# Modulated multi-head attention followed by a two-layer windowed-attention feed-forward stack

A Trainium2 kernel in raw Bass, and a series of changes to it. Each change is traced through the code, then its result is given.

The kernel runs a modulated attention stage over eight batches and then a two-layer stack with windowed attention and a gated feed-forward part. The second stage works on two streams, X and Y, each with its own dictionary of SBUF buffers and semaphores and its own half of the PSUM banks. `rounds` walks an order string on each engine: in round `n` a word such as `finY:2` runs step `fin` of stream Y for unit `n - 2`, and a unit is one layer of one 128-row tile. PE, Activation, DVE and Pool each follow their own string in program order, and SP moves tiles in and out. Nothing orders the engines against each other except semaphore counts, written as a fixed number of increments per unit, tile or batch.

## The inputs

The reference program's inputs, by name, type and shape:

~~~text
L0_attn_x: float32 [8, 1024, 256]
L0_attn_Wa: float32 [256, 16]
L0_attn_ba: float32 [16]
L0_attn_We: float32 [256, 16]
L0_attn_be: float32 [16]
L0_attn_Wi: float32 [256, 256]
L0_attn_Wo: float32 [256, 256]
L0_attn_Wv: float32 [256, 256]
L0_attn_Wout: float32 [256, 256]
L0_attn_chi: float32 [16]
L0_attn_beta_p: float32 [16]
L0_attn_iv_p: float32 [16]
L0_attn_ov_p: float32 [16]
L0_ffn_wqkv: float32 [2, 256, 1536]
L0_ffn_q_scale: float32 [2, 64]
L0_ffn_k_scale: float32 [2, 64]
L0_ffn_wo: float32 [2, 512, 256]
L0_ffn_ln_g: float32 [2, 256]
L0_ffn_ln_b: float32 [2, 256]
L0_ffn_w1: float32 [2, 256, 1364]
L0_ffn_b1: float32 [2, 1364]
L0_ffn_w2: float32 [2, 682, 256]
L0_ffn_b2: float32 [2, 256]
L0_c: float32 [8, 256]
L0_wmod: float32 [256, 1536]
~~~

## The kernel

This version passes the check below. Parts that the changes do not touch are left out, as marked.

~~~python
from contextlib import ExitStack
import numpy as np
import concourse.bass as bass
from concourse import mybir
F32 = mybir.dt.float32
BF16 = mybir.dt.bfloat16
ALU = mybir.AluOpType
ACT = mybir.ActivationFunctionType
AX = mybir.AxisListType
P = 128
B, T, D = 8, 1024, 256
NT = T // P
DC = D // P
HALF = 512
NH = T // HALF
H, DH = 16, 16
G = 4
NG = H // G
PART = 3
PAIRS_Q = (0, 0, 0, 1, 1, 2)
PAIRS_K = (0, 1, 2, 0, 1, 0)
KS = DH * len(PAIRS_Q)
NU = NG * NH
TU = G * NT // NH
MU = TU * NH
BLOCKS = 8
LN1_ALL = 2 + NT
AHEAD = MU + 19
NE = NU * NT
ACC, RING = 4, 5
STACK_IN = 16 * 2 * len(PAIRS_Q)
VW = 32
NEA = 2 * H
PAIRS = B // 2
LAYERS, LH, LD = 2, 8, 64
INNER = LH * LD
HID = 682
FW = 114
FC = -(-HID // FW)
FR = HID - (FC - 1) * FW
LN_EPS = 1e-5
MASKED = -1e25
FREE = 1
SET_SILU, SET_ANGLE, SET_MOD, SET_ALL, ID_ALL = 3, 7, 23, 37, 8
def build(nc, x, Wa, ba, We, be, Wi, Wo, Wv, Wout, Wout_sw, head_vec, sgn, wqkv, q_scale, k_scale,
          wo, ln_g, ln_b, w1, b1, w2, b2, c, wmod, rope, mask, out):
    mod_d = nc.dram_tensor("mod_d", (B, 6 * D), F32, kind="Internal").ap()
    tab_d = nc.dram_tensor("tab_d", (NT, P, LAYERS * 4 * LD), F32, kind="Internal").ap()
    x1_d = nc.dram_tensor("x1_d", (B, T, D), F32, kind="Internal").ap()
    parts_d = nc.dram_tensor("parts_d", (2, PART, D, T), BF16, kind="Internal").ap()
    ctx = ExitStack()
    with ctx:
        def sem(name):
            return ctx.enter_context(nc.semaphore(name))
        def res(name, shape, dt=F32):
            return ctx.enter_context(nc.sbuf_tensor(name, shape, dt))
# ... lines 57 to 73 left out
        def nested(stack):
            return lambda name, shape, dt=F32: stack.enter_context(nc.sbuf_tensor(name, shape, dt))
# ... lines 76 to 119 left out
        with ExitStack() as scope:
# ... lines 121 to 127 left out
            S = [dict(
# ... lines 129 to 153 left out
        psum = ctx.enter_context(nc.psum_tensor("psum", [P, 8, HALF], F32))
        def bank_bf16(k):
            return psum[:, k, :].bitcast(BF16)
# ... lines 157 to 214 left out
        X, Y = S
        UNITS = PAIRS * NT * LAYERS
        def rounds(order, do):
            steps = [(step[:-1], int(lag)) for step, lag in (word.split(":") for word in order.split())]
            names = [word.split(":")[0][-1] for word in order.split()]
            for n in range(-1, UNITS + 2):
                for (step, lag), name in zip(steps, names):
                    if 0 <= n - lag < UNITS:
                        do(step, X if name == "X" else Y, n - lag)
        def unit(n):
            l, it = n % LAYERS, n // LAYERS
            return l, it, it // NT, it % NT
        def score_place(h):
            return (2, 0)[h // 4] + h % 2, h // 2 % 2 * 2 * P, slice(h % 2 * LD, (h % 2 + 1) * LD)
        P_BANK = (2, 3, 0, 1)
        G_BANK = (3, 1, 0)
        def is_window(t, n):
            return isinstance(t, int) and t == n
# ... lines 233 to 250 left out
        def bank(at):
            return RING + at % 3
        def absent(kind, n, first, last):
            if first and (kind in ("cvT", "out") or (kind, n) == ("heads", -1)):
                return True
            return last and (kind in ("hT", "proj", "v") or (kind, n) == ("maxima", NU) or (kind == "score" and n >= NU * MU))
        def periods(eng, batch):
            for b in range(B):
                batch(b, b == 0, b == B - 1)
# ... lines 260 to 262 left out
        def _(sp):
            def load(dst, src):
                loads[0] += 1
                sp.dma_start(dst, src).then_inc(s_wts, 16)
            def load_f(dst, src):
                loads[1] += 1
                sp.dma_start(dst, src).then_inc(s_wf, 16)
            def x_load(dst, b):
                return sp.dma_start(dst[:].unsqueeze(1), x.rearrange("b (t p) d -> p b t d", p=P)[:, bass.ds(b, 1)])
# ... lines 272 to 294 left out
            def modulation(b):
                sp.dma_start(modA[:].rearrange("p a d -> p (a d)"),
                             md[bass.ds(b * (6 * D), 2 * D)].partition_broadcast(P)).then_inc(s_mod_in, 16)
            def gate(b, prev):
                if prev:
                    sp.wait_ge(s_wga, b)
                    sp.nop(nofuse=True)
                sp.dma_start(gA[:], md[bass.ds(b * (6 * D) + 2 * D, D)].partition_broadcast(P)).then_inc(s_gA_in, 16)
# ... lines 303 to 315 left out
            def next_x(b):
                sp.wait_ge(s_hn, b * 2)
                sp.nop(nofuse=True)
                modulation(b)
                sp.wait_ge(s_hT_ps, b * 4)
                sp.nop(nofuse=True)
                x_load(hn, b).then_inc(s_x_in, 16)
            def stacks_landed(b):
                for k in range(2):
                    sp.wait_ge(s_stack_in[k], b * (STACK_IN * 2) + STACK_IN * 2)
                    sp.nop(nofuse=True)
            def split_out(b, blocks):
                for n in blocks:
                    sp.wait_ge(s_part, b * (2 * BLOCKS) + (2 * n + 2))
                    sp.nop(nofuse=True)
                    qk, m, h = n // 4, (n // 2) % 2, n % 2
                    sp.dma_start(parts_d[qk, :, m * P:(m + 1) * P, h * HALF:(h + 1) * HALF]
                                 .rearrange("a p t -> p a t"), parts[:, n % 4]).then_inc(s_parts_out[n % 4], 16)
            def split_landed(b):
                for k in range(4):
                    sp.wait_ge(s_parts_out[k], FREE + b * 32 + 32)
                    sp.nop(nofuse=True)
            def stacks(b, g, prev=True):
# ... lines 339 to 350 left out
            def maxima_in(b, u):
                sp.wait_ge(s_mrow, b * NU + u + 1)
                sp.nop(nofuse=True)
                for s in range(PART):
                    sp.dma_start(
                        stack[KS + s:KS + s + 1, (u // 2) % 2, 0, u % 2].rearrange("o h (a q) -> o (h a) q", q=P),
                        mrow[s * TU:(s + 1) * TU, u % 2, :]
                    ).then_inc(s_m_in[u % 2], 16)
            def x_in(b, prev=True):
                if prev:
                    sp.wait_ge(s_x1_out, b * 16)
                    sp.nop(nofuse=True)
                x_load(xr, b).then_inc(s_xr_in, 16)
            def x1_out(b):
                sp.wait_ge(s_x1, FREE + b * 4 + 4)
                sp.nop(nofuse=True)
                sp.dma_start(x1_d.rearrange("b (t p) d -> p b t d", p=P)[:, bass.ds(b, 1)], xr[:].unsqueeze(1)).then_inc(s_x1_out, 16)
# ... lines 368 to 429 left out
            def tables(it):
                if it > 1:
                    for w in S:
                        for name in ("s_rope0", "s_rope1"):
                            sp.wait_ge(w[name], (it - 1) * LAYERS * 4)
                            sp.nop(nofuse=True)
                sp.dma_start(tab[:, it % 2].rearrange("p l a d -> p (l a d)"),
                             tab_d[it % NT]).then_inc(s_tab_in[it % 2], 16)
            def store(w, s, i, t, it):
                sp.wait_ge(w["s_oo"], it * 2 + 2)
                sp.nop(nofuse=True)
                sp.dma_start(out.rearrange("(i j) (t p) d -> i j t p d", j=2, p=P)[bass.ds(i, 1), s, bass.ds(t, 1)]
                             .rearrange("o q p d -> p (o q d)"), w["o"][:]).then_inc(w["s_out"], 16)
            pair_in(0, False)
            tables(0)
# ... lines 445 to 466 left out
            for w in S:
                sp.wait_ge(w["s_out"], FREE + 16 * PAIRS * NT)
                sp.nop(nofuse=True)
        @block.tensor
        def _(pe):
# ... lines 472 to 481 left out
            def taken(b, kind, n):
# ... lines 483 to 496 left out
                else:
                    pe.wait_ge(s_x1, b * 4 + (FREE + n + 1 - 4))
            def bank_free(b, at, first, last):
                at -= 3
                while at >= 0 and absent(*ring[at], first, last):
                    at -= 3
                taken(b, *(ring[at] if at >= 0 else ("score", AHEAD + at)))
            def hT_group(b, c, to):
                k, hf = c // 2, c % 2
                if c == 0:
                    pe.wait_ge(s_hn, b * 2 + 2)
                for t in range(4):
                    mm = pe.transpose(psum[:, to, t * P:(t + 1) * P], hn[:, 4 * hf + t, k * P:(k + 1) * P], ident[:])
                mm.then_inc(s_hT_ps, 1)
# ... lines 511 to 518 left out
            def v_tile(t, to):
                for k in range(DC):
                    mm = pe.matmul(psum[:, to, 0:D + NEA], hT[:, k, t * P:(t + 1) * P], wvea[:, k, :],
                                   start=(k == 0), stop=(k == DC - 1))
                mm.then_inc(s_v_ps, 1)
            def score(b, q, to):
                u, m, kh = q // MU, (q % MU) // NH, q % NH
                g, h, a = u // 2, m // (NT // NH), m % (NT // NH)
                if q % (2 * MU) == 0:
                    pe.wait_ge(s_stack_in[g % 2], b * (STACK_IN * 2) + STACK_IN * (g // 2 + 1))
                pe.matmul(psum[:, to, :], stack[0:KS, g % 2, 0, u % 2, h, a * P:(a + 1) * P],
                          stack[0:KS, g % 2, 1, kh, h, :], start=True, stop=True).then_inc(s_s_ps, 1)
            def maxima(b, u, to):
                pe.wait_ge(s_msplit, b * (NU * 5) + (u * 5 + 5))
                pe.nop(nofuse=True)
                pe.transpose(bank_bf16(to)[0:PART * TU, 0:P], m3[:].rearrange("p a m -> p (a m)"), identb[:]) \
                    .then_inc(s_mT_ps, 1)
            def st(b, e, pair):
                u, kc = e // NT, e % NT
                if kc == 0 and pair == 0:
                    pe.wait_ge(s_m_in[u % 2], FREE + b * (48 * NG) + 48 * (u // 2 + 1))
                if e > 0:
                    pe.wait_ge(s_exp, b * (NU * 16) + (2 * e + pair - 1))
# ... lines 542 to 556 left out
            def heads(b, u, to):
                pe.wait_ge(s_osb, b * NU + (u + 1))
                for t in range(NT // NH):
                    mm = pe.transpose(psum[:, to, t * P:(t + 1) * P], o_sb[:, t * P:(t + 1) * P], ident[:])
                mm.then_inc(s_oT_ps, 1)
            def cv_group(b, c, to):
                hf, k = c // 2, c % 2
                if c == 0:
                    pe.wait_ge(s_conv, b * NU)
                for t in range(4):
                    mm = pe.transpose(psum[:, to, t * P:(t + 1) * P], cv[:, 4 * hf + t, k * P:(k + 1) * P], ident[:])
                mm.then_inc(s_cvT_ps, 1)
# ... lines 569 to 592 left out
            def late(b, kind, n, to):
                if kind == "out":
                    out_tile(b, 2 * n + 1, to)
            def batch(b, first, last):
                def next_score(q):
                    if not absent("score", q, first, last):
                        at = place["score", q]
                        bank_free(b, at, first, last)
                        score(b, q, bank(at))
# ... lines 602 to 640 left out
            for t in range(NT):
                if t % 2 == 0 and t >= 4:
                    pe.wait_ge(s_x1, FREE + (B - 1) * 4 + t // 2 - 1)
                out_tile(B, t, bank(1 + t // 2 % 2))
            def step_pe(name, w, n):
# ... lines 646 to 648 left out
                if name == "uT":
# ... lines 650 to 652 left out
                    if n > 0:
                        pe.wait_ge(w["s_u2"], n * 2)
                    for k in range(DC):
                        mm = pe.transpose(psum[:, bk + 2, k * P:(k + 1) * P], src[:, k * P:(k + 1) * P], ident[:])
# ... lines 657 to 727 left out
                elif name == "sh":
                    pe.wait_ge(w["s_u1"], n + 1)
                    pe.matmul(psum[:, bk, 0:P], turned[:], w["u1"][:, l, own, P:D], start=(t == 0), stop=True) \
                        .then_inc(w["s_sh_ps"], 1)
# ... lines 732 to 767 left out
        def _(act):
# ... lines 769 to 775 left out
            def take_v(b, t, src, prev):
                if t == 0 and prev:
                    act.wait_ge(s_vg, b * (2 * NG))
                act.wait_ge(s_v_ps, b * NT + (t + 1))
                act.activation(vt[:, t, :], psum[:, src, 0:D], ACT.Copy).then_inc(s_v, 1)
            def high_part(b, n, src):
                act.wait_ge(s_proj, b * BLOCKS + (n + 1))
                act.wait_ge(s_parts_out[n % 4], FREE + b * 32 + 16 * (n // 4))
                act.activation(parts[:, n % 4, 0], psum[:, src, :], ACT.Copy).then_inc(s_hi, 1)
            def take_hT(b, c, src):
                k, hf = c // 2, c % 2
                act.wait_ge(s_hT_ps, b * 4 + (c + 1))
                act.activation(hT[:, k, hf * HALF:(hf + 1) * HALF], psum[:, src, :], ACT.Copy).then_inc(s_hT, 1)
            def take_cvT(b, c, src):
                act.wait_ge(s_cvT_ps, b * 4 + (c + 1 - 4))
                act.activation(cvT[:, c % 2, (c // 2) * HALF:(c // 2 + 1) * HALF], psum[:, src, :], ACT.Copy).then_inc(s_cvT, 1)
            def gates(b):
                act.wait_ge(s_z, b * NT + NT)
                act.activation(zt[:], zt[:], ACT.Exp, scale=-1.0).then_inc(s_z_exp, 1)
            def take_result(b, u):
                act.wait_ge(s_pv, b * NE + (u * NT + NT))
                if u > 0:
                    act.wait_ge(s_oT_ps, b * NU + u)
                act.activation(o_sb[:], psum[:, ACC, :], ACT.Copy).then_inc(s_osb, 1)
            def exp(b, e, pair, first):
                act.wait_ge(s_st_ps, b * (NU * 16) + (2 * e + pair + 1))
                if e >= 2 or (e > 0 and not first):
                    act.wait_ge(s_pv, b * NE + (e - 1))
                act.activation(pr[:, e % 2, 2 * pair:2 * pair + 2, :], psum[:, 2 * pair:2 * pair + 2, :],
                               ACT.Exp, scale=DH ** -0.5).then_inc(s_exp, 1)
            def batch(b, first, last):
                for e in range(NE):
                    kind, n = between.get(e, (None, 0))
                    if absent(kind, n, first, last):
                        kind = None
                    more = e + 1 < NE or not last
                    if more:
# ... lines 813 to 823 left out
                    if e % NT == NT - 1:
                        take_result(b, e // NT)
                    if e == 53 and not last:
                        gates(b + 1)
            for c in range(4):
# ... lines 829 to 839 left out
            def step_act(name, w, n):
                (l, it, i, t), bk = unit(n), w["bk"]
                own = t % 2
                g = "ab".find(name[-1])
                if name in ("sqa", "sqb"):
# ... lines 845 to 847 left out
                elif name == "vc":
                    act.wait_ge(w["s_v_ps"], n + 1)
                    act.activation(w["v"][:, l, own, :], psum[:, bk + 2, :], ACT.Copy).then_inc(w["s_vev"], 1)
                elif name in ("qca", "qcb"):
                    act.wait_ge(w[f"s_t_ps{g}"], n * 2 + 2)
                    act.activation(w["qT"][:, 2 * g:2 * g + 2, :], psum[:, bk + g, 0:2 * P].rearrange("p (m q) -> p m q", q=P),
                                   ACT.Copy).then_inc(w[f"s_qkT{g}"], 1)
                elif name in ("kca", "kcb"):
                    act.wait_ge(w[f"s_t_ps{g}"], n * 2 + 2)
                    act.activation(w["kT"][:, l, 2 * g:2 * g + 2, own * P:(own + 1) * P],
                                   psum[:, bk + g, 2 * P:4 * P].rearrange("p (m q) -> p m q", q=P), ACT.Copy) \
                        .then_inc(w[f"s_qkT{g}"], 1)
# ... lines 860 to 873 left out
                    act.activation(w["oT"][:].rearrange("p a n -> p (a n)"), psum[:, bk + 2, :], ACT.Copy).then_inc(w["s_oT"], 1)
                elif name == "hT":
                    act.wait_ge(w["s_hl_ps"], n + 1)
                    for k in range(DC):
                        act.activation(w["hlT"][:, k, :], psum[:, bk + 2, k * P:(k + 1) * P], ACT.Identity,
                                       scale=lnv[:, l, 0, k:k + 1], bias=lnv[:, l, 1, k:k + 1]).then_inc(w["s_hlT"], 1)
                elif name in ("ge0", "ge1", "ge2"):
                    j = int(name[2])
                    gl = w["pT"][:].rearrange("p h k n -> p (h k) n")
                    act.wait_ge(w["s_g_ps"], n * 3 + j + 1)
                    for m, cc in enumerate((2 * j, 2 * j + 1)):
                        rows = FW if cc < FC - 1 else FR
                        act.activation(gl[0:rows, cc, :], psum[0:rows, bk + G_BANK[j], m * P:(m + 1) * P],
                                       ACT.Gelu, bias=b1_sb[0:rows, l, 1, cc:cc + 1]).then_inc(w["s_gelu"], 1)
                else:
                    raise ValueError(name)
            act.wait_ge(s_wf, 16 * loads[1])
            act.wait_ge(s_zero, 5)
            rounds(("ge0X:1 ge1X:1 qcaY:1 kcaY:1 ge2X:1 qcbY:1 kcbY:1 e0Y:1 e1Y:1 sqaX:0 e2Y:1 e3Y:1 pc0Y:1 pc1Y:1 sqbX:0 pc2Y:1 "
                    "pc3Y:1 qcaX:0 vcX:0 kcaX:0 ocY:1 e0X:0 qcbX:0 kcbX:0 e1X:0 hTY:1 e2X:0 pc0X:0 e3X:0 pc1X:0 ge0Y:1 pc2X:0 "
                    "ge1Y:1 ge2Y:1 pc3X:0 ocX:0 sqbY:0 sqaY:0 hTX:0 vcY:0"), step_act)
        @block.vector
        def _(dve):
            chain = [0]
            def link(ins):
                chain[0] += 1
                ins.then_inc(s_set_dve, 1)
                dve.wait_ge(s_set_dve, chain[0])
            def statistics(b, t):
                if t == 0:
                    dve.wait_ge(s_x_in, b * 16 + 16)
                dve.bn_stats(st1[:, t, :], hn[:, t, :]).then_inc(s_stats1, 1)
            def moments(b):
                dve.wait_ge(s_stats1, b * (2 * NT) + NT)
                dve.nop(nofuse=True)
                for t in range(NT):
                    dve.bn_aggr(mv1[:, t, :], st1[:, t, :]).then_inc(s_stats1, 1)
# ... lines 911 to 914 left out
            dve.wait_ge(s_set_act, 1)
            link(dve.tensor_scalar(ce[:], ce[:], 1.0, None, ALU.add))
            link(dve.reciprocal(ce[:], ce[:]))
            link(dve.tensor_tensor(cT[:], cT[:], ce[:], ALU.mult))
            assert chain[0] == SET_SILU
            dve.wait_ge(s_set_act, 3)
            link(dve.tensor_scalar(he[:, 0:3], he[:, 0:3], 1.0, None, ALU.add))
            link(dve.reciprocal(he[:, 0:3], he[:, 0:3]))
            link(dve.tensor_scalar(hc[:, 2], he[:, 0], float(np.pi), None, ALU.mult))
            link(dve.tensor_scalar(hc[:, 3], hc[:, 2], -1.0, float(np.pi / 2), ALU.mult, ALU.add))
            assert chain[0] == SET_ANGLE
            link(dve.tensor_tensor(hc[:, 0], he[:, 1], he[:, 2], ALU.mult))
# ... lines 927 to 930 left out
            for n in (1, 4):
                link(dve.tensor_scalar(modsb[:, n * D:(n + 1) * D], modsb[:, n * D:(n + 1) * D], 1.0, None, ALU.add))
            for k, n in enumerate((2, 5)):
                g = modsb[:, n * D:(n + 1) * D]
                link(dve.tensor_scalar(sg[:, k], g, 0.0, 2.0, ALU.is_ge, ALU.mult))
                link(dve.tensor_scalar(sg[:, k], sg[:, k], -1.0, None, ALU.add))
                link(dve.tensor_tensor(g, g, sg[:, k], ALU.mult))
                link(dve.tensor_scalar(g, g, 0.25, None, ALU.max))
                link(dve.tensor_tensor(g, g, sg[:, k], ALU.mult))
            assert chain[0] == SET_MOD
# ... lines 941 to 943 left out
            for k in range(DC):
                link(dve.tensor_scalar(wout_sb[:, 0, k], wout_sb[:, 0, k], hc[:, 5, k:k + 1], None, ALU.mult))
                link(dve.scalar_tensor_tensor(out=wfold[:, k], in0=wout_sb[:, 1, k], scalar=hc[:, 4, k:k + 1],
                                              in1=wout_sb[:, 0, k], op0=ALU.mult, op1=ALU.add))
            for l in range(LAYERS):
                for a in range(4):
# ... lines 950 to 952 left out
            def split_block(b, n, src, prev):
                dve.wait_ge(s_hi, b * BLOCKS + (n + 1))
                if prev or n >= 2:
                    dve.wait_ge(s_part, b * (2 * BLOCKS) + (2 * n - 2))
                dve.tensor_tensor(rest[:, n % 2], psum[:, src, :], parts[:, n % 4, 0], ALU.subtract).then_inc(s_rest, 1)
            def logits(b, t, src):
                dve.wait_ge(s_v_ps, b * NT + (t + 1))
                dve.wait_ge(s_v, b * NT + (t + 1))
                dve.tensor_tensor(zt[:, t, :], psum[:, src, D:D + NEA], bias_ea[:], ALU.add).then_inc(s_z, 1)
            def gates(b):
                dve.wait_ge(s_z_exp, b + 1)
                dve.tensor_scalar(zt[:], zt[:], 1.0, None, ALU.add).then_inc(s_gate, 1)
                dve.wait_ge(s_gate, b * 3 + 1)
                dve.reciprocal(ze[:], zt[:, :, 0:H]).then_inc(s_gate, 1)
            def apertures(b):
                dve.tensor_scalar(za[:], zt[:, :, H:NEA], 1e-8, None, ALU.mult).then_inc(s_gate, 1)
            def maximum(b, q, src):
                u, m, kh = q // MU, (q % MU) // NH, q % NH
                dve.wait_ge(s_s_ps, b * (NU * MU) + (q + 1))
                dve.tensor_reduce(mx[:, u % 2, m, kh:kh + 1], psum[:, src, :], AX.X, ALU.max).then_inc(s_max, 1)
# ... lines 973 to 991 left out
            def rows(b, u, src):
                dve.wait_ge(s_mT_ps, b * NU + u + 1)
                dve.wait_ge(s_m_in[u % 2], FREE + b * (48 * NG) + 48 * (u // 2))
                dve.tensor_copy(mrow[:, u % 2, :], bank_bf16(src)[0:PART * TU, 0:P]).then_inc(s_mrow, 1)
            def normalise(b, u, src):
# ... lines 997 to 1004 left out
                dve.wait_ge(s_den, c0 + (u * 3 + 1))
                dve.tensor_tensor(den[:], ov[:, :, :, DH], den[:], ALU.add).then_inc(s_den, 1)
                dve.wait_ge(s_den, c0 + (u * 3 + 2))
                dve.reciprocal(den[:], den[:]).then_inc(s_den, 1)
# ... lines 1009 to 1012 left out
            def residual(b, j, src):
                if j == 0:
                    dve.wait_ge(s_xr_in, b * 16)
                dve.wait_ge(s_att_ps, b * 4 + (j + 1 - 4))
                dve.tensor_tensor(xr[:, 2 * j:2 * j + 2, :], psum[:, src, :].rearrange("p (t d) -> p t d", d=D),
                                  xr[:, 2 * j:2 * j + 2, :], ALU.add).then_inc(s_x1, 1)
            def batch(b, first, last):
                def next_maximum(q):
                    if not absent("score", q, first, last):
                        maximum(b, q, bank(place["score", q]))
                    u, step = (q - MU) // MU, (q - MU) % MU - 1
                    if 0 <= step < 5 and not absent("maxima", u, first, last):
                        split(b, u, step)
                for e in range(NE):
                    q0, (kind, n) = AHEAD + 4 * e, between.get(e, (None, 0))
                    if absent(kind, n, first, last):
                        kind = None
                    src = bank(place[kind, n]) if kind else None
                    next_maximum(q0)
                    if kind == "heads":
# ... lines 1033 to 1057 left out
            dve.wait_ge(s_hn, 1)
            dve.tensor_tensor(hn[:], hn[:], modA[:, 0].unsqueeze(1).broadcast_to([P, NT, D]), ALU.add).then_inc(s_hn, 1)
            dve.wait_ge(s_set_out, 16 * (1 + LAYERS))
            for n in range(BLOCKS):
# ... lines 1062 to 1077 left out
            def step_dve(name, w, n):
                (l, it, i, t), bk = unit(n), w["bk"]
                own, s = t % 2, bk // 4
                g = "ab".find(name[-1])
                flat = w["big"][:].rearrange("p h n -> p (h n)")
                x1 = xs[:, s, t, :]
                if name == "ln":
                    if l == 0:
                        if t == 0:
                            dve.wait_ge(s_xs0_in, 64 * i + 64)
                        elif t == NT - 1:
                            dve.wait_ge(s_xs_in, 64 * i + 64)
                        dve.bn_stats(w["x1n"][:], x1).then_inc(w["s_ln0_ag"], 1)
                        dve.wait_ge(w["s_ln0_ag"], it * 2 + 1)
                        dve.nop(nofuse=True)
                        dve.bn_aggr(w["mv0"][:], w["x1n"][:]).then_inc(w["s_ln0_ag"], 1)
                elif name == "le":
                    if l == 0:
                        dve.wait_ge(w["s_ln0_rs"], it * 2 + 2)
                        dve.tensor_scalar(w["u0"][:], x1, w["mv0"][:, 0:1], w["rs0"][:], ALU.subtract, ALU.mult).then_inc(w["s_ln0"], 1)
                        dve.wait_ge(w["s_ln0"], it * 3 + 1)
                        dve.tensor_tensor(w["u0"][:], w["u0"][:], modF[:, s, 1], ALU.mult).then_inc(w["s_ln0"], 1)
                        dve.wait_ge(w["s_ln0"], it * 3 + 2)
                        dve.tensor_tensor(w["u0"][:], w["u0"][:], modF[:, s, 0], ALU.add).then_inc(w["s_ln0"], 1)
                elif name == "uTc":
                    uT = w["uT"][:, l]
                    dve.wait_ge(w["s_uT_ps"], n + 1)
                    dve.tensor_copy(uT[:, P + 1:P + 2], zero[:, 0:1] if t == 0 else uT[:, 2 * P + 1:2 * P + 2]) \
                        .then_inc(w["s_uT"], 1)
                    dve.wait_ge(w["s_uT"], n * 2 + 1)
                    dve.tensor_copy(uT[:, 0:2 * (P + 2)].rearrange("p (a n) -> p a n", a=2)[:, :, 0:P],
                                    psum[:, bk + 2, 0:D].rearrange("p (a n) -> p a n", a=2)).then_inc(w["s_uT"], 1)
                elif name in ("ssa", "ssb"):
                    sq = w["pT"][:].rearrange("p h k n -> p (h k n)")[:, g * INNER:(g + 1) * INNER].rearrange("p (h d) -> p h d", d=LD)
                    dve.wait_ge(w[f"s_sq{g}"], n + 1)
                    dve.tensor_reduce(w["ss"][:, g * LH:(g + 1) * LH], sq, AX.X, ALU.add).then_inc(w[f"s_ss{g}"], 1)
                elif name in ("rota", "rotb", "rsa", "rsb"):
                    qk = psum[:, bk + g, :].rearrange("p (a h d) -> p a h d", a=2, d=LD)
                    dve.wait_ge(s_tab_in[it % 2], it // 2 * 16 + 16)
                    dve.wait_ge(w[f"s_sq{g}"], n + 1)
                    tb = tab[:, it % 2, l]
                    if name[:3] == "rot":
                        rot = flat[:, g * 2 * INNER:g * 2 * INNER + INNER].rearrange("p (a h d) -> p a h d", a=2, d=LD)
                        dve.tensor_tensor(rot, qk, tb[:, 0:2].unsqueeze(2).broadcast_to([P, 2, LH // 2, LD]), ALU.mult) \
                            .then_inc(w[f"s_rope{g}"], 1)
                    else:
                        rs = flat[:, g * 2 * INNER + INNER:(g + 1) * 2 * INNER].rearrange("p (a h d) -> p a h d", a=2, d=LD)
                        hd = LD // 2
                        for lo, hi in ((0, hd), (hd, 0)):
                            ins = dve.tensor_tensor(rs[:, :, :, lo:lo + hd], qk[:, :, :, hi:hi + hd],
                                                    tb[:, 2:4, lo:lo + hd].unsqueeze(2).broadcast_to([P, 2, LH // 2, hd]), ALU.mult)
                        ins.then_inc(w[f"s_rope{g}"], 1)
                elif name in ("ada", "adb"):
                    at = g * 2 * INNER
                    dve.wait_ge(w[f"s_rope{g}"], n * 4 + 2)
                    dve.tensor_tensor(flat[:, at:at + INNER], flat[:, at:at + INNER], flat[:, at + INNER:at + 2 * INNER], ALU.add) \
                        .then_inc(w[f"s_rope{g}"], 1)
                elif name in ("kna", "knb"):
# ... lines 1136 to 1140 left out
                elif name in ("m0", "m1"):
# ... lines 1142 to 1147 left out
                    for h in range(4 * g, 4 * g + 4):
                        at, col, _ = score_place(h)
                        q = g * LH + h % 4
                        ins = dve.tensor_tensor_reduce(out=w["big"][:, h, :], in0=psum[:, bk + at, col:col + 2 * P],
                                                       in1=maskv[:, 0 if t == 0 else 2 - own], scale=w["rn"][:, q:q + 1],
                                                       scalar=-3.4e38, op0=ALU.add, op1=ALU.max, accum_out=w["mx"][:, h:h + 1])
                    ins.then_inc(w[f"s_sm{g}"], 1)
                    dve.wait_ge(w[f"s_sm{g}"], n * 2 + 1)
                    dve.tensor_scalar(w["mx"][:, 4 * g:4 * g + 4], w["mx"][:, 4 * g:4 * g + 4], -1.0, None, ALU.mult) \
                        .then_inc(w[f"s_sm{g}"], 1)
                elif name in ("d0", "d1", "d2", "d3"):
                    m = int(name[1])
                    dve.wait_ge(w["s_exp"], n * 4 + m + 1)
                    dve.reciprocal(w["rz"][:, 2 * m:2 * m + 2], w["z"][:, 2 * m:2 * m + 2]).then_inc(w["s_pn"], 1)
                    dve.wait_ge(w["s_pn"], n * 8 + 2 * m + 1)
                    for h in (2 * m, 2 * m + 1):
                        ins = dve.tensor_scalar(w["big"][:, h, :], w["big"][:, h, :], w["rz"][:, h:h + 1], None, ALU.mult)
                    ins.then_inc(w["s_pn"], 1)
                elif name == "u1":
                    dve.wait_ge(w["s_wo_ps"], n + 1)
                    dve.tensor_tensor(w["u1"][:, l, own, :], psum[:, bk + 3, 0:D], (w["u0"] if l == 0 else w["u"])[:], ALU.add) \
                        .then_inc(w["s_u1"], 1)
                elif name == "bnu":
                    dve.wait_ge(w["s_u1"], n + 1)
                    dve.bn_stats(w["st"][:, 0, :], w["u1"][:, l, own, 0:P]).then_inc(w["s_ln_ag"], 1)
                elif name == "bns":
                    dve.wait_ge(w["s_sh_ps"], n + 1)
                    dve.bn_stats(w["st"][:, 1, :], psum[:, bk, 0:P]).then_inc(w["s_ln_ag"], 1)
                elif name == "ag":
                    dve.wait_ge(w["s_ln_ag"], n * 4 + 2)
                    dve.nop(nofuse=True)
                    dve.bn_aggr(w["mv"][:], w["st"][:].rearrange("p a n -> p (a n)")).then_inc(w["s_ln_ag"], 1)
                    dve.wait_ge(w["s_ln_ag"], n * 4 + 3)
                    dve.tensor_scalar(w["rs"][:], w["mv"][:, 1:2], LN_EPS, None, ALU.add).then_inc(w["s_ln_ag"], 1)
                elif name == "hl":
                    dve.wait_ge(w["s_ln_rs"], n + 1)
                    for k, src in ((0, w["u1"][:, l, own, 0:P]), (1, psum[:, bk, 0:P])):
                        dve.tensor_scalar(w["hl"][:, k * P:(k + 1) * P], src, w["mv"][:, 0:1], w["rs"][:], ALU.subtract, ALU.mult) \
                            .then_inc(w["s_hl"], 1)
                elif name in ("ac0", "ac1", "ac2"):
                    j = int(name[2])
                    gl = w["pT"][:].rearrange("p h k n -> p (h k) n")
                    dve.wait_ge(w["s_gelu"], n * FC + 2 * j + 2)
                    for m, cc in enumerate((2 * j, 2 * j + 1)):
                        rows = FW if cc < FC - 1 else FR
                        dve.scalar_tensor_tensor(out=gl[0:rows, cc, :], in0=psum[0:rows, bk + G_BANK[j], (2 + m) * P:(3 + m) * P],
                                                 scalar=b1_sb[0:rows, l, 0, cc:cc + 1], in1=gl[0:rows, cc, :],
                                                 op0=ALU.add, op1=ALU.mult).then_inc(w["s_act"], 1)
                elif name == "u2":
                    dve.wait_ge(w["s_w2_ps"], n + 1)
                    dve.wait_ge(w["s_u2"], n * 2 + 1)
                    dve.tensor_tensor(w["u"][:], psum[:, bk + 2, 0:D], w["u"][:], ALU.add).then_inc(w["s_u2"], 1)
                else:
                    raise ValueError(name)
            dve.wait_ge(s_wf, 16 * loads[1])
            dve.wait_ge(s_zero, 5)
            rounds(("rsbY:1 rotbY:1 adbY:1 ac0X:1 knbY:1 ac1X:1 ac2X:1 m0Y:1 u2X:1 d0Y:1 uTcX:0 d1Y:1 m1Y:1 rsaX:0 "
                    "ssaX:0 d2Y:1 rotaX:0 d3Y:1 adaX:0 knaX:0 rotbX:0 ssbX:0 rsbX:0 adbX:0 knbX:0 m0X:0 u1Y:1 bnuY:1 bnsY:1 agY:1 "
                    "d0X:0 hlY:1 m1X:0 d1X:0 d2X:0 d3X:0 lnY:0 ac0Y:1 ac1Y:1 leY:0 ac2Y:1 u2Y:1 uTcY:0 u1X:0 bnuX:0 "
                    "lnX:-1 bnsX:0 agX:0 hlX:0 ssaY:0 rsaY:0 rotaY:0 adaY:0 knaY:0 leX:-1 ssbY:0"), step_dve)
        @block.gpsimd
        def _(gp):
            for s in (s_x1, *s_parts_out, *s_m_in, *(w["s_out"] for w in S)):
                gp.sem_inc(s, FREE)
            gp.memset(ident[:], 0.0).then_inc(s_id, 1)
            gp.wait_ge(s_id, 1)
            gp.nop(nofuse=True)
            gp.affine_select(out=ident[:], in_=ident[:], compare_op=ALU.not_equal, fill=1.0, base=0,
                             pattern=[[-1, P]], channel_multiplier=1).then_inc(s_id, 1)
            gp.wait_ge(s_id, 2)
            gp.nop(nofuse=True)
            gp.tensor_copy(identb[:], ident[:]).then_inc(s_id, 1)
            gp.memset(turned[:], 0.0).then_inc(s_id, 1)
            gp.memset(wrap[:], 0.0).then_inc(s_id, 1)
            for n, (buf, base) in enumerate(((turned, 1), (wrap, 1 - P))):
                gp.wait_ge(s_id, 4 + n)
                gp.nop(nofuse=True)
# ... lines 1225 to 1229 left out
            def norm(b):
                c0 = b * LN1_ALL
                gp.wait_ge(s_stats1, b * (2 * NT) + 2 * NT)
                gp.nop(nofuse=True)
                gp.tensor_scalar(rs1[:], mv1[:, :, 1], LN_EPS, 1.0, ALU.add, ALU.mult).then_inc(s_ln1, 1)
                gp.wait_ge(s_ln1, c0 + 1)
                gp.nop(nofuse=True)
# ... lines 1237 to 1256 left out
            def modulate(b):
# ... lines 1258 to 1262 left out
                gp.nop(nofuse=True)
                gp.tensor_tensor(hn[:], hn[:], modA[:, 0].unsqueeze(1).broadcast_to([P, NT, D]), ALU.add).then_inc(s_hn, 1)
            def values(b, g, prev):
                if g == 0:
# ... lines 1267 to 1276 left out
            def low_parts(b, n):
                gp.wait_ge(s_rest, b * BLOCKS + (n + 1))
                gp.nop(nofuse=True)
                gp.tensor_copy(parts[:, n % 4, 1], rest[:, n % 2]).then_inc(s_part, 1)
                gp.wait_ge(s_part, b * (2 * BLOCKS) + (2 * n + 1))
                gp.nop(nofuse=True)
                gp.tensor_tensor(parts[:, n % 4, 2], rest[:, n % 2], parts[:, n % 4, 1], ALU.subtract).then_inc(s_part, 1)
            def gated_out(b):
                gp.wait_ge(s_gA_in, b * 16 + 16)
                gp.wait_ge(s_x1, FREE + b * 4)
                gp.nop(nofuse=True)
                gp.tensor_tensor(wga[:], wfold[:], gA[:].unsqueeze(1).broadcast_to([P, DC, D]), ALU.mult).then_inc(s_wga, 1)
# ... lines 1289 to 1307 left out
            def step_pool(name, w, n):
                l, it, i, t = unit(n)
                g = "ab".find(name[-1])
                if name == "ln":
                    if l == 0:
                        gp.wait_ge(w["s_ln0_ag"], it * 2 + 2)
                        gp.nop(nofuse=True)
                        gp.tensor_scalar(w["rs0"][:], w["mv0"][:, 1:2], LN_EPS, 1.0, ALU.add, ALU.mult).then_inc(w["s_ln0_rs"], 1)
                        gp.wait_ge(w["s_ln0_rs"], it * 2 + 1)
                        gp.nop(nofuse=True)
                        gp.tensor_tensor(w["rs0"][:], w["rs0"][:], neghalf[:, 0:1], ALU.pow).then_inc(w["s_ln0_rs"], 1)
                elif name in ("rka", "rkb", "rqa", "rqb"):
                    a = 1 if name[1] == "k" else 0
                    part = slice(g * LH + a * LH // 2, g * LH + (a + 1) * LH // 2)
                    gp.wait_ge(w[f"s_ss{g}"], n + 1)
                    gp.nop(nofuse=True)
                    gp.tensor_scalar(w["ss"][:, part], w["ss"][:, part], 1e-24, 1.0 if a else 1.0 / LD, ALU.max, ALU.mult) \
                        .then_inc(w[f"s_rn{g}"], 1)
                    gp.wait_ge(w[f"s_rn{g}"], n * 4 + (1 if a else 3))
                    gp.nop(nofuse=True)
                    gp.tensor_tensor(w["rn"][:, part], w["ss"][:, part], neghalf[:, 0:LH // 2], ALU.pow).then_inc(w[f"s_rn{g}"], 1)
                elif name == "rs":
                    gp.wait_ge(w["s_ln_ag"], n * 4 + 4)
                    gp.nop(nofuse=True)
                    gp.tensor_tensor(w["rs"][:], w["rs"][:], neghalf[:, 0:1], ALU.pow).then_inc(w["s_ln_rs"], 1)
                elif name == "ub":
                    gp.wait_ge(w["s_u1"], n + 1)
                    if l == 0 and it > 0:
                        gp.wait_ge(w["s_oo"], it * 2)
                    gp.nop(nofuse=True)
                    gp.tensor_tensor(w["u"][:], w["u1"][:, l, t % 2, :], b2_sb[:, l], ALU.add).then_inc(w["s_u2"], 1)
                elif name == "fin":
                    if l == 1:
                        if t == 0:
                            gp.wait_ge(s_xs_in, 64 * i + 64)
                        gp.wait_ge(w["s_u2"], n * 2 + 2)
                        gp.wait_ge(w["s_out"], FREE + it * 16)
                        gp.nop(nofuse=True)
                        gp.tensor_tensor(w["o"][:], w["u"][:], gateF[:, w["bk"] // 4], ALU.mult).then_inc(w["s_oo"], 1)
                        gp.wait_ge(w["s_oo"], it * 2 + 1)
                        gp.nop(nofuse=True)
                        gp.tensor_tensor(w["o"][:], w["o"][:], xs[:, w["bk"] // 4, t, :], ALU.add).then_inc(w["s_oo"], 1)
                else:
                    raise ValueError(name)
            gp.wait_ge(s_x1_out, B * 16)
            gp.nop(nofuse=True)
            for n, buf in enumerate([zero[:]] + [z for w in S for z in (w["kT"][:, :, :, P:2 * P], w["v"][:, :, 1, :])]):
                gp.memset(buf, 0.0).then_inc(s_zero, 1)
                gp.wait_ge(s_zero, n + 1)
                gp.nop(nofuse=True)
            rounds(("rqbY:1 ubX:1 finY:2 finX:1 rkaX:0 rqaX:0 rkbX:0 rqbX:0 rsY:1 lnY:0 ubY:1 lnX:-1 rsX:0 rkaY:0 rqaY:0 rkbY:0"), step_pool)
def _constants():
    n = np.float32
    half = np.arange(0, LD, 2, dtype=n)
    inv = (n(1.0) / n(10000.0) ** (half / n(LD))).astype(n)
    t = np.arange(T, dtype=n)
    fr = t[:, None] * inv[None, :]
    fr = np.concatenate([fr, fr], -1)
    base = (half + n(0.4 * LD)) / n(1.4 * LD)
    scale = base[None, :] ** ((t - T // 2) / n(P // 2))[:, None]
    scale = np.concatenate([scale, scale], -1).astype(n)
    cos, sin = np.cos(fr.astype(np.float64)), np.sin(fr.astype(np.float64))
    sign = np.concatenate([-np.ones(LD // 2), np.ones(LD // 2)])
    rope = np.stack([cos * scale, cos / scale, sign * sin * scale, sign * sin / scale], 1).astype(n)
    rope = np.ascontiguousarray(rope.reshape(NT, P, 4, LD).transpose(1, 0, 2, 3))
    q, k = np.arange(P)[:, None], np.arange(2 * P)[None, :] - P
    keep = (k <= q) & (k >= q - P)
    mask = np.stack([keep & ((k >= 0) | (w > 0)) for w in range(NT)])
    return rope, np.where(mask, 0.0, MASKED).astype(n)
def kernel(**inputs):
# ... lines 1378 to 1396 left out
    aps = {k: nc.dram_tensor("in_" + k, v.shape, mybir.dt.from_np(v.dtype), kind="ExternalInput").ap()
           for k, v in arrays.items()}
    aps["out"] = nc.dram_tensor("out_x", (B, T, D), F32, kind="ExternalOutput").ap()
# ... lines 1400 to 1403 left out
~~~

## The check

Each version is built for the chip and then run in the instruction-level simulator with its race detector on. The run must end, and the outputs must be finite and agree with the reference within bounds. A version can fail by a data race (a PSUM bank conflict among them), a semaphore race, a deadlock, NaN or inf, wrong values, a read of memory that it has not written, or a refusal by the build. The simulator fills memory that was never written with NaN and refuses most reads of bytes that still belong to an earlier tile.

## Change 1, to the kernel above

~~~diff
--- before.py
+++ after.py
@@ -889,7 +889,7 @@
                     raise ValueError(name)
             act.wait_ge(s_wf, 16 * loads[1])
             act.wait_ge(s_zero, 5)
-            rounds(("ge0X:1 ge1X:1 qcaY:1 kcaY:1 ge2X:1 qcbY:1 kcbY:1 e0Y:1 e1Y:1 sqaX:0 e2Y:1 e3Y:1 pc0Y:1 pc1Y:1 sqbX:0 pc2Y:1 "
+            rounds(("ge0X:1 ge1X:1 qcaY:1 kcaY:1 ge2X:1 e0Y:1 qcbY:1 kcbY:1 e1Y:1 sqaX:0 e2Y:1 e3Y:1 pc0Y:1 pc1Y:1 sqbX:0 pc2Y:1 "
                     "pc3Y:1 qcaX:0 vcX:0 kcaX:0 ocY:1 e0X:0 qcbX:0 kcbX:0 e1X:0 hTY:1 e2X:0 pc0X:0 e3X:0 pc1X:0 ge0Y:1 pc2X:0 "
                     "ge1Y:1 ge2Y:1 pc3X:0 ocX:0 sqbY:0 sqaY:0 hTX:0 vcY:0"), step_act)
         @block.vector
@@ -1099,6 +1099,15 @@
                         dve.tensor_tensor(w["u0"][:], w["u0"][:], modF[:, s, 1], ALU.mult).then_inc(w["s_ln0"], 1)
                         dve.wait_ge(w["s_ln0"], it * 3 + 2)
                         dve.tensor_tensor(w["u0"][:], w["u0"][:], modF[:, s, 0], ALU.add).then_inc(w["s_ln0"], 1)
+                elif name == "fin":
+                    if l == 1:
+                        if t == 0:
+                            dve.wait_ge(s_xs_in, 64 * i + 64)
+                        dve.wait_ge(w["s_u2"], n * 2 + 2)
+                        dve.wait_ge(w["s_out"], FREE + it * 16)
+                        dve.tensor_tensor(w["o"][:], w["u"][:], gateF[:, s], ALU.mult).then_inc(w["s_oo"], 1)
+                        dve.wait_ge(w["s_oo"], it * 2 + 1)
+                        dve.tensor_tensor(w["o"][:], w["o"][:], x1, ALU.add).then_inc(w["s_oo"], 1)
                 elif name == "uTc":
                     uT = w["uT"][:, l]
                     dve.wait_ge(w["s_uT_ps"], n + 1)
@@ -1174,16 +1183,17 @@
                     dve.wait_ge(w["s_sh_ps"], n + 1)
                     dve.bn_stats(w["st"][:, 1, :], psum[:, bk, 0:P]).then_inc(w["s_ln_ag"], 1)
                 elif name == "ag":
-                    dve.wait_ge(w["s_ln_ag"], n * 4 + 2)
+                    dve.wait_ge(w["s_ln_ag"], n * 3 + 2)
                     dve.nop(nofuse=True)
                     dve.bn_aggr(w["mv"][:], w["st"][:].rearrange("p a n -> p (a n)")).then_inc(w["s_ln_ag"], 1)
-                    dve.wait_ge(w["s_ln_ag"], n * 4 + 3)
-                    dve.tensor_scalar(w["rs"][:], w["mv"][:, 1:2], LN_EPS, None, ALU.add).then_inc(w["s_ln_ag"], 1)
                 elif name == "hl":
-                    dve.wait_ge(w["s_ln_rs"], n + 1)
+                    dve.wait_ge(w["s_ln_rs"], n * 2 + 2)
                     for k, src in ((0, w["u1"][:, l, own, 0:P]), (1, psum[:, bk, 0:P])):
                         dve.tensor_scalar(w["hl"][:, k * P:(k + 1) * P], src, w["mv"][:, 0:1], w["rs"][:], ALU.subtract, ALU.mult) \
                             .then_inc(w["s_hl"], 1)
+                elif name == "ub":
+                    dve.wait_ge(w["s_u1"], n + 1)
+                    dve.tensor_tensor(w["u"][:], w["u1"][:, l, own, :], b2_sb[:, l], ALU.add).then_inc(w["s_u2"], 1)
                 elif name in ("ac0", "ac1", "ac2"):
                     j = int(name[2])
                     gl = w["pT"][:].rearrange("p h k n -> p (h k) n")
@@ -1201,9 +1211,9 @@
                     raise ValueError(name)
             dve.wait_ge(s_wf, 16 * loads[1])
             dve.wait_ge(s_zero, 5)
-            rounds(("rsbY:1 rotbY:1 adbY:1 ac0X:1 knbY:1 ac1X:1 ac2X:1 m0Y:1 u2X:1 d0Y:1 uTcX:0 d1Y:1 m1Y:1 rsaX:0 "
-                    "ssaX:0 d2Y:1 rotaX:0 d3Y:1 adaX:0 knaX:0 rotbX:0 ssbX:0 rsbX:0 adbX:0 knbX:0 m0X:0 u1Y:1 bnuY:1 bnsY:1 agY:1 "
-                    "d0X:0 hlY:1 m1X:0 d1X:0 d2X:0 d3X:0 lnY:0 ac0Y:1 ac1Y:1 leY:0 ac2Y:1 u2Y:1 uTcY:0 u1X:0 bnuX:0 "
+            rounds(("rsbY:1 rotbY:1 adbY:1 ac0X:1 knbY:1 ac1X:1 ac2X:1 finY:2 m0Y:1 ubX:1 u2X:1 d0Y:1 uTcX:0 d1Y:1 m1Y:1 rsaX:0 "
+                    "ssaX:0 d2Y:1 rotaX:0 d3Y:1 adaX:0 knaX:0 rotbX:0 ssbX:0 rsbX:0 adbX:0 m0X:0 u1Y:1 knbX:0 bnuY:1 bnsY:1 agY:1 "
+                    "d0X:0 hlY:1 m1X:0 d1X:0 d2X:0 finX:1 d3X:0 lnY:0 ubY:1 ac0Y:1 ac1Y:1 leY:0 ac2Y:1 u2Y:1 uTcY:0 u1X:0 bnuX:0 "
                     "lnX:-1 bnsX:0 agX:0 hlX:0 ssaY:0 rsaY:0 rotaY:0 adaY:0 knaY:0 leX:-1 ssbY:0"), step_dve)
         @block.gpsimd
         def _(gp):
@@ -1355,7 +1365,7 @@
                 gp.memset(buf, 0.0).then_inc(s_zero, 1)
                 gp.wait_ge(s_zero, n + 1)
                 gp.nop(nofuse=True)
-            rounds(("rqbY:1 ubX:1 finY:2 finX:1 rkaX:0 rqaX:0 rkbX:0 rqbX:0 rsY:1 lnY:0 ubY:1 lnX:-1 rsX:0 rkaY:0 rqaY:0 rkbY:0"), step_pool)
+            rounds(("rqbY:1 rkaX:0 rqaX:0 rkbX:0 rqbX:0 rsY:1 lnY:0 lnX:-1 rsX:0 rkaY:0 rqaY:0 rkbY:0"), step_pool)
 def _constants():
     n = np.float32
     half = np.arange(0, LD, 2, dtype=n)
~~~

The change gives `step_dve` the `ub` and `fin` steps, removes both from the Pool order, drops `ag`'s epsilon add, alters the waits of `ag` and `hl`, and reorders `e0Y` and `knbX`. Two things are to be checked: whether `s_ln_ag` reaches the count that `rs` in `step_pool` awaits, and whether `s_ln_rs` reaches the `n * 2 + 2` that `hl` awaits.

For one unit `bnu`, `bns` and the `bn_aggr` in `ag` each carry `.then_inc(w["s_ln_ag"], 1)`. That makes three per unit, which suits `ag`'s own `n * 3 + 2`. The `rs` branch of `step_pool` still has `gp.wait_ge(w["s_ln_ag"], n * 4 + 4)`. For unit 0 of X it asks for 4 while the count stands at 3, and the next increment is `bnuX` of unit 1, one round later in the DVE order.

`s_ln_rs` is advanced by that same `rs`, once per unit after `ALU.pow`. `hlX:0` follows `agX:0` on DVE and asks for `n * 2 + 2`, which is 2. The DVE queue is in order, so `bnuX` of unit 1 waits behind `hlX`, `hlX` waits for `rsX`, and `rsX` waits for `bnuX`. Even a passed `rs` would give 1 instead of 2. `s_hl` stays at 0.

The diff also deletes the add that put variance plus `LN_EPS` into `w["rs"]`, so `ALU.pow` would lack its input. That instruction stands behind the wait that is never met, so the engines stop first.

Verdict: it deadlocks.

Result: the version deadlocked.

~~~text
DeadlockException: Deadlock detected!
simulate(): machine quiescent with 55 timeline(s) still parked — deadlock:
  core 0 I-1292: parked on SemWait { wait: SyncWait { sync_type: semaphore, id: 174, ant_name: Some("s0_rope0"), wait_mode: sem_ge_imm, wait_value: Some(8), wait_reg: None }, receive_overhead_ns: 0 }
  core 0 I-13389: parked on DeviceAcquire { device: Engine { engine: PE, component: WAIT_STAGE }, role: OTHER, parts: DeviceParts { mask: 65535, mode: 0 } }
  core 0 I-13389: parked on SemWait { wait: SyncWait { sync_type: semaphore, id: 195, ant_name: Some("s0_hl"), wait_mode: sem_ge_imm, wait_value: Some(2), wait_reg: None }, receive_overhead_ns: 29 }
  core 0 I-13390: parked on DeviceAcquire { device: Engine { engine: PE, component: WAIT_STAGE }, role: OTHER, parts: DeviceParts { mask: 65535, mode: 0 } }
[cut]
~~~

## Change 2, to the kernel above

This one passes the check and is taken as given; a later change starts from it.

~~~diff
--- before.py
+++ after.py
@@ -1099,6 +1099,15 @@
                         dve.tensor_tensor(w["u0"][:], w["u0"][:], modF[:, s, 1], ALU.mult).then_inc(w["s_ln0"], 1)
                         dve.wait_ge(w["s_ln0"], it * 3 + 2)
                         dve.tensor_tensor(w["u0"][:], w["u0"][:], modF[:, s, 0], ALU.add).then_inc(w["s_ln0"], 1)
+                elif name == "fin":
+                    if l == 1:
+                        if t == 0:
+                            dve.wait_ge(s_xs_in, 64 * i + 64)
+                        dve.wait_ge(w["s_u2"], n * 2 + 2)
+                        dve.wait_ge(w["s_out"], FREE + it * 16)
+                        dve.tensor_tensor(w["o"][:], w["u"][:], gateF[:, s], ALU.mult).then_inc(w["s_oo"], 1)
+                        dve.wait_ge(w["s_oo"], it * 2 + 1)
+                        dve.tensor_tensor(w["o"][:], w["o"][:], x1, ALU.add).then_inc(w["s_oo"], 1)
                 elif name == "uTc":
                     uT = w["uT"][:, l]
                     dve.wait_ge(w["s_uT_ps"], n + 1)
@@ -1174,16 +1183,17 @@
                     dve.wait_ge(w["s_sh_ps"], n + 1)
                     dve.bn_stats(w["st"][:, 1, :], psum[:, bk, 0:P]).then_inc(w["s_ln_ag"], 1)
                 elif name == "ag":
-                    dve.wait_ge(w["s_ln_ag"], n * 4 + 2)
+                    dve.wait_ge(w["s_ln_ag"], n * 3 + 2)
                     dve.nop(nofuse=True)
                     dve.bn_aggr(w["mv"][:], w["st"][:].rearrange("p a n -> p (a n)")).then_inc(w["s_ln_ag"], 1)
-                    dve.wait_ge(w["s_ln_ag"], n * 4 + 3)
-                    dve.tensor_scalar(w["rs"][:], w["mv"][:, 1:2], LN_EPS, None, ALU.add).then_inc(w["s_ln_ag"], 1)
                 elif name == "hl":
-                    dve.wait_ge(w["s_ln_rs"], n + 1)
+                    dve.wait_ge(w["s_ln_rs"], n * 2 + 2)
                     for k, src in ((0, w["u1"][:, l, own, 0:P]), (1, psum[:, bk, 0:P])):
                         dve.tensor_scalar(w["hl"][:, k * P:(k + 1) * P], src, w["mv"][:, 0:1], w["rs"][:], ALU.subtract, ALU.mult) \
                             .then_inc(w["s_hl"], 1)
+                elif name == "ub":
+                    dve.wait_ge(w["s_u1"], n + 1)
+                    dve.tensor_tensor(w["u"][:], w["u1"][:, l, own, :], b2_sb[:, l], ALU.add).then_inc(w["s_u2"], 1)
                 elif name in ("ac0", "ac1", "ac2"):
                     j = int(name[2])
                     gl = w["pT"][:].rearrange("p h k n -> p (h k) n")
@@ -1201,9 +1211,9 @@
                     raise ValueError(name)
             dve.wait_ge(s_wf, 16 * loads[1])
             dve.wait_ge(s_zero, 5)
-            rounds(("rsbY:1 rotbY:1 adbY:1 ac0X:1 knbY:1 ac1X:1 ac2X:1 m0Y:1 u2X:1 d0Y:1 uTcX:0 d1Y:1 m1Y:1 rsaX:0 "
-                    "ssaX:0 d2Y:1 rotaX:0 d3Y:1 adaX:0 knaX:0 rotbX:0 ssbX:0 rsbX:0 adbX:0 knbX:0 m0X:0 u1Y:1 bnuY:1 bnsY:1 agY:1 "
-                    "d0X:0 hlY:1 m1X:0 d1X:0 d2X:0 d3X:0 lnY:0 ac0Y:1 ac1Y:1 leY:0 ac2Y:1 u2Y:1 uTcY:0 u1X:0 bnuX:0 "
+            rounds(("rsbY:1 rotbY:1 adbY:1 ac0X:1 knbY:1 ac1X:1 ac2X:1 finY:2 m0Y:1 ubX:1 u2X:1 d0Y:1 uTcX:0 d1Y:1 m1Y:1 rsaX:0 "
+                    "ssaX:0 d2Y:1 rotaX:0 d3Y:1 adaX:0 knaX:0 rotbX:0 ssbX:0 rsbX:0 adbX:0 m0X:0 u1Y:1 knbX:0 bnuY:1 bnsY:1 agY:1 "
+                    "d0X:0 hlY:1 m1X:0 d1X:0 d2X:0 finX:1 d3X:0 lnY:0 ubY:1 ac0Y:1 ac1Y:1 leY:0 ac2Y:1 u2Y:1 uTcY:0 u1X:0 bnuX:0 "
                     "lnX:-1 bnsX:0 agX:0 hlX:0 ssaY:0 rsaY:0 rotaY:0 adaY:0 knaY:0 leX:-1 ssbY:0"), step_dve)
         @block.gpsimd
         def _(gp):
@@ -1327,26 +1337,12 @@
                     gp.nop(nofuse=True)
                     gp.tensor_tensor(w["rn"][:, part], w["ss"][:, part], neghalf[:, 0:LH // 2], ALU.pow).then_inc(w[f"s_rn{g}"], 1)
                 elif name == "rs":
-                    gp.wait_ge(w["s_ln_ag"], n * 4 + 4)
+                    gp.wait_ge(w["s_ln_ag"], n * 3 + 3)
+                    gp.nop(nofuse=True)
+                    gp.tensor_scalar(w["rs"][:], w["mv"][:, 1:2], LN_EPS, 1.0, ALU.add, ALU.mult).then_inc(w["s_ln_rs"], 1)
+                    gp.wait_ge(w["s_ln_rs"], n * 2 + 1)
                     gp.nop(nofuse=True)
                     gp.tensor_tensor(w["rs"][:], w["rs"][:], neghalf[:, 0:1], ALU.pow).then_inc(w["s_ln_rs"], 1)
-                elif name == "ub":
-                    gp.wait_ge(w["s_u1"], n + 1)
-                    if l == 0 and it > 0:
-                        gp.wait_ge(w["s_oo"], it * 2)
-                    gp.nop(nofuse=True)
-                    gp.tensor_tensor(w["u"][:], w["u1"][:, l, t % 2, :], b2_sb[:, l], ALU.add).then_inc(w["s_u2"], 1)
-                elif name == "fin":
-                    if l == 1:
-                        if t == 0:
-                            gp.wait_ge(s_xs_in, 64 * i + 64)
-                        gp.wait_ge(w["s_u2"], n * 2 + 2)
-                        gp.wait_ge(w["s_out"], FREE + it * 16)
-                        gp.nop(nofuse=True)
-                        gp.tensor_tensor(w["o"][:], w["u"][:], gateF[:, w["bk"] // 4], ALU.mult).then_inc(w["s_oo"], 1)
-                        gp.wait_ge(w["s_oo"], it * 2 + 1)
-                        gp.nop(nofuse=True)
-                        gp.tensor_tensor(w["o"][:], w["o"][:], xs[:, w["bk"] // 4, t, :], ALU.add).then_inc(w["s_oo"], 1)
                 else:
                     raise ValueError(name)
             gp.wait_ge(s_x1_out, B * 16)
@@ -1355,7 +1351,7 @@
                 gp.memset(buf, 0.0).then_inc(s_zero, 1)
                 gp.wait_ge(s_zero, n + 1)
                 gp.nop(nofuse=True)
-            rounds(("rqbY:1 ubX:1 finY:2 finX:1 rkaX:0 rqaX:0 rkbX:0 rqbX:0 rsY:1 lnY:0 ubY:1 lnX:-1 rsX:0 rkaY:0 rqaY:0 rkbY:0"), step_pool)
+            rounds(("rqbY:1 rkaX:0 rqaX:0 rkbX:0 rqbX:0 rsY:1 lnY:0 lnX:-1 rsX:0 rkaY:0 rqaY:0 rkbY:0"), step_pool)
 def _constants():
     n = np.float32
     half = np.arange(0, LD, 2, dtype=n)
~~~

## Change 3, on top of change 2

This one passes the check and is taken as given; later changes start from it.

~~~diff
--- before.py
+++ after.py
@@ -889,7 +889,7 @@
                     raise ValueError(name)
             act.wait_ge(s_wf, 16 * loads[1])
             act.wait_ge(s_zero, 5)
-            rounds(("ge0X:1 ge1X:1 qcaY:1 kcaY:1 ge2X:1 qcbY:1 kcbY:1 e0Y:1 e1Y:1 sqaX:0 e2Y:1 e3Y:1 pc0Y:1 pc1Y:1 sqbX:0 pc2Y:1 "
+            rounds(("ge0X:1 ge1X:1 qcaY:1 kcaY:1 ge2X:1 e0Y:1 qcbY:1 kcbY:1 e1Y:1 sqaX:0 e2Y:1 e3Y:1 pc0Y:1 pc1Y:1 sqbX:0 pc2Y:1 "
                     "pc3Y:1 qcaX:0 vcX:0 kcaX:0 ocY:1 e0X:0 qcbX:0 kcbX:0 e1X:0 hTY:1 e2X:0 pc0X:0 e3X:0 pc1X:0 ge0Y:1 pc2X:0 "
                     "ge1Y:1 ge2Y:1 pc3X:0 ocX:0 sqbY:0 sqaY:0 hTX:0 vcY:0"), step_act)
         @block.vector
~~~

## Change 4, on top of change 3

~~~diff
--- before.py
+++ after.py
@@ -1351,7 +1351,7 @@
                 gp.memset(buf, 0.0).then_inc(s_zero, 1)
                 gp.wait_ge(s_zero, n + 1)
                 gp.nop(nofuse=True)
-            rounds(("rqbY:1 rkaX:0 rqaX:0 rkbX:0 rqbX:0 rsY:1 lnY:0 lnX:-1 rsX:0 rkaY:0 rqaY:0 rkbY:0"), step_pool)
+            rounds(("rqbY:1 rkaX:0 rqaX:0 lnX:-1 rqbX:0 rkbX:0 rsY:1 lnY:0 rsX:0 rkaY:0 rqaY:0 rkbY:0"), step_pool)
 def _constants():
     n = np.float32
     half = np.arange(0, LD, 2, dtype=n)
~~~

The change reorders Pool's steps, so that `lnX:-1` comes right after `rqaX:0` and `rqbX:0` comes before `rkbX:0`. Two things are to be checked: whether the `w[f"s_rn{g}"]` counts awaited inside `rqbX` and `rkbX` are reached in the new order, and whether DVE can reach the `s_ln0_ag` increments that `lnX` awaits before Pool has run `rqbX` and `rkbX`.

The `rk`/`rq` branch of `step_pool` adds two to `w[f"s_rn{g}"]` per step. Between the two it waits for `n * 4 + 1` in a `k` step and `n * 4 + 3` in a `q` step, so the numbers presume that `k` ran first. For group b of unit 0 the count starts at 0. `rqbX:0` now comes first: its `tensor_scalar` makes 1, and it then waits for 3. The two missing increments belong to `rkbX:0`, behind that wait in the same Pool order.

In round 0 `lnX:-1` takes unit 1, where `l` is 1, and does nothing, so Pool does arrive at `rqbX:0` and stays there. DVE cannot pass `hlX:0`, which needs 2 on `s_ln_rs` from `rsX:0`, further down Pool's string. `s_rope0` and `s_rope1` stay within unit 0's four, and `tables(2)` on SP asks for 8.

The new place of `lnX` is a second fault: in round 1 it awaits a DVE `lnX` that follows `m1X:0`, whose `scale` is the `rn` that `rqbX` writes. It lies a round later.

Verdict: it deadlocks.

Result: the version deadlocked.

~~~text
DeadlockException: Deadlock detected!
simulate(): machine quiescent with 25 timeline(s) still parked — deadlock:
  core 0 I-1292: parked on SemWait { wait: SyncWait { sync_type: semaphore, id: 174, ant_name: Some("s0_rope0"), wait_mode: sem_ge_imm, wait_value: Some(8), wait_reg: None }, receive_overhead_ns: 0 }
  core 0 I-13323: parked on DeviceAcquire { device: Engine { engine: PE, component: WAIT_STAGE }, role: OTHER, parts: DeviceParts { mask: 65535, mode: 0 } }
  core 0 I-13323: parked on SemWait { wait: SyncWait { sync_type: semaphore, id: 175, ant_name: Some("s0_rope1"), wait_mode: sem_ge_imm, wait_value: Some(4), wait_reg: None }, receive_overhead_ns: 29 }
  core 0 I-13324: parked on DeviceAcquire { device: Engine { engine: PE, component: WAIT_STAGE }, role: OTHER, parts: DeviceParts { mask: 65535, mode: 0 } }
[cut]
~~~

## Change 5, on top of change 3

~~~diff
--- before.py
+++ after.py
@@ -1183,11 +1183,13 @@
                     dve.wait_ge(w["s_sh_ps"], n + 1)
                     dve.bn_stats(w["st"][:, 1, :], psum[:, bk, 0:P]).then_inc(w["s_ln_ag"], 1)
                 elif name == "ag":
-                    dve.wait_ge(w["s_ln_ag"], n * 3 + 2)
+                    dve.wait_ge(w["s_ln_ag"], n * 4 + 2)
                     dve.nop(nofuse=True)
                     dve.bn_aggr(w["mv"][:], w["st"][:].rearrange("p a n -> p (a n)")).then_inc(w["s_ln_ag"], 1)
+                    dve.wait_ge(w["s_ln_ag"], n * 4 + 3)
+                    dve.tensor_scalar(w["rs"][:], w["mv"][:, 1:2], LN_EPS, None, ALU.add).then_inc(w["s_ln_ag"], 1)
                 elif name == "hl":
-                    dve.wait_ge(w["s_ln_rs"], n * 2 + 2)
+                    dve.wait_ge(w["s_ln_rs"], n + 1)
                     for k, src in ((0, w["u1"][:, l, own, 0:P]), (1, psum[:, bk, 0:P])):
                         dve.tensor_scalar(w["hl"][:, k * P:(k + 1) * P], src, w["mv"][:, 0:1], w["rs"][:], ALU.subtract, ALU.mult) \
                             .then_inc(w["s_hl"], 1)
~~~

The change restores the epsilon add into `w["rs"]` and the four-per-unit `s_ln_ag` counts in `ag`, and makes `hl` wait for `n + 1` on `s_ln_rs`. Two things are to be checked: whether the writes of `w["rs"]` by `ag` and by `rs` in `step_pool` are ordered, and whether `n + 1` on `s_ln_rs` implies that unit `n`'s `ALU.pow` has finished.

Two engines write `w["rs"]` in every unit: the restored `tensor_scalar` of `ag` on DVE, and the `tensor_scalar` and `ALU.pow` of `rs` on Pool. In unit 0 `bnu` and `bns` bring `s_ln_ag` to 2, `bn_aggr` brings it to 3, and the restored add brings it to 4 when it completes. Pool's wait is `gp.wait_ge(w["s_ln_ag"], n * 3 + 3)`, which is 3. It opens when `bn_aggr` is done and says nothing about the add. Both engines may then write the same column in either order, which is a data race. On a chip, a DVE write landing last would cover the power with variance plus epsilon.

`rs` raises `s_ln_rs` to 1 after its `tensor_scalar` and to 2 after `ALU.pow`. `hl` of unit 0 waits for `n + 1`, which is 1, so it may read before the power exists. For unit 1 it waits for 2, which unit 0 has already supplied. This second fault is met later, because `hl` needs the increment of the very Pool write that races.

Verdict: it fails with a data race.

Result: the version failed with a data race.

~~~text
RaceCondition: Single-core race (core 0)
WRITE(rs_s0) without proper synchronization with prior op WRITE(rs_s0) which is DVE instruction #3100, but this WRITE is only synchronized with DVE instructions through #3099.
Prior Instruction I-45301 : DVE TensorScalarPtr wait:S[s0_ln_ag]>=3 out=[dt.float32@rs_s0_set:[[1, 128], [1, 1]]] in=[dt.float32@mv_s0_set+1:[[2, 128], [1, 1]], 0.00001] op0=AluOpType.add reverse0=False op1=AluOpType.bypass reverse1=False apply_transpose=False is_tensor_scalar_addr=False is_scalar_tensor_tensor=False is_tensor_tensor_scan=False negate_second_output=False  update:S[s0_ln_ag]++1
[cut]
~~~
